# A change to a kernel

A Trainium2 kernel in raw Bass. Each change is traced through the code before it is run; then its result is given, and at the end why.

## The inputs

From the reference program:

~~~python
kernel_name = 'mk_seq_preln_d2_jaxref_r8_3b0ab9'
~~~

The reference program's inputs, by name, type and shape:

~~~text
L0_attn_x: float32 [8, 256, 256]
L0_attn_w_qkv: float32 [256, 768]
L0_attn_w_out: float32 [256, 256]
L0_attn_q_gamma: float32 [16]
L0_attn_k_gamma: float32 [16]
L0_ffn_router_w: float32 [16, 256]
L0_ffn_router_bias: float32 [16]
L0_ffn_Wu: float32 [16, 256, 128]
L0_ffn_Wg: float32 [16, 256, 128]
L0_ffn_Wd: float32 [16, 128, 256]
L0_ffn_Su: float32 [1, 256, 256]
L0_ffn_Sg: float32 [1, 256, 256]
L0_ffn_Sd: float32 [1, 256, 256]
L1_attn_w_q: float32 [256, 256]
L1_attn_w_kv: float32 [32, 256]
L1_attn_w_proj: float32 [256, 256]
L1_attn_b_proj: float32 [256]
L1_ffn_router_w: float32 [256, 32]
L1_ffn_router_bias: float32 [32]
L1_ffn_w_gate: float32 [32, 256, 128]
L1_ffn_w_up: float32 [32, 256, 128]
L1_ffn_w_down: float32 [32, 128, 256]
L1_ffn_sw_gate: float32 [256, 256]
L1_ffn_sw_up: float32 [256, 256]
L1_ffn_sw_down: float32 [256, 256]
~~~

## The kernel

This version passes the check below. Parts that the changes do not touch are left out, as marked.

~~~python
# ... lines 1 to 4 stand in the diff
F32R = mybir.dt.float32r
I32 = mybir.dt.int32
ALU = mybir.AluOpType
ACT = mybir.ActivationFunctionType
AX_X = mybir.AxisListType.X
P = 128
H = 256
FC = H // P
B, N = 8, 256
T = B * N
NT = T // P
TB = N // P
NH, HD = 16, 16
PAIRS = NH // 2
STK = 4 * HD
QUADS = PAIRS // 2
TRI = N + P
HV = 32
HALF_HEADS = NH // 2
NEG = -1e30
LN_EPS = 1e-5
# ... lines 26 to 28 left out
BLK = 512
# ... lines 30 to 35 left out
EXPERTS = (16, 32)
TOPK = (2, 8)
PAD = 16
REGION = P + T
# ... lines 40 to 42 left out
def row_width(layer):
    return H + 2 * EXPERTS[layer]
# ... lines 45 to 54 left out
class Chain:
    def __init__(self, sem, per_round):
        self.sem, self.per_round = sem, per_round
# ... lines 58 to 63 left out
    def wait(self, eng):
        eng.wait_ge(self.sem, self.base + self.n)
    def end(self):
        assert self.n == self.per_round, (self.n, self.per_round)
def wait(eng, sem, value):
    if isinstance(value, int) and value <= 0:
        return
    eng.wait_ge(sem, value)
# ... lines 72 to 80 left out
def passed(eng, sem):
    eng.sem_inc(sem, 1)
def split_passes(hi_a, lo_a, hi_b, lo_b):
    return ((hi_a, hi_b), (hi_a, lo_b), (lo_a, hi_b))
def prepare(nc, env, x_tiles, plain, weights, rope, tri_dram, dram):
    ident, ident_r, mask_r, sel_head, half_neg = (
# ... lines 87 to 89 left out
    with semaphores(nc) as make_sem, ExitStack() as ctx:
# ... lines 91 to 149 left out
        def _(act):
            for (dram, *_), raw, sem in zip(weights, raws, loaded):
                act.dma_start(raw[:], dram).then_inc(sem, 16)
            for (_, _, hi, _), raw, sem in zip(weights, raws, loaded):
                act.wait_ge(sem, 16)
                nc.scalar.activation(hi[:], raw[:], ACT.Copy).then_inc(hi_done, 1)
        @block.vector
        def _(dve):
# ... lines 158 to 164 left out
            nc.vector.tensor_tensor(sel_head[:], head[:, 0].unsqueeze(2).to_broadcast([P, NH, P]),
                                    head[:, 1].unsqueeze(2).to_broadcast([P, NH, P]), ALU.add).then_inc(rounded, 1)
            for i, ((_, _, hi, lo), raw, sem) in enumerate(zip(weights, raws, loaded)):
                dve.wait_ge(sem, 16)
                dve.wait_ge(hi_done, i + 1)
                nc.vector.tensor_tensor(lo[:], raw[:], hi[:].bitcast(F32), ALU.subtract).then_inc(lo_done, 1)
            dve.wait_ge(rope_loaded, 32)
            dve.wait_ge(gamma_loaded, 32)
            for t in range(TB):
                nc.vector.tensor_tensor(tab_c[:, t], gam[:], cs[:, 0, t].unsqueeze(1).to_broadcast([P, 2, HD]),
                                        ALU.mult)
                for a, b in ((0, half), (half, 0)):
                    last = nc.vector.tensor_tensor(
                        tab_s[:, t, :, a:a + half], gam[:, :, b:b + half],
                        cs[:, 1, t, a:a + half].unsqueeze(1).to_broadcast([P, 2, half]), ALU.mult)
            last.then_inc(tables_done, 1)
            dve.wait_ge(tri_loaded, 16)
            nc.vector.tensor_copy(env["tri_r"][:], tri[:]).then_inc(tables_done, 1)
# ... lines 183 to 189 stand in the diff
        wts["qkv_hi"], wts["qkv_lo"], wts["out_hi"], wts["out_lo"], wts["tab_c"], wts["tab_s"])
    bias = wts.get("bias")
    multi = layer == 0
    NK = NH if multi else 1
    QK = (NH + NK) * HD
# ... lines 195 to 198 left out
    NQ, NV = 3, 4
# ... lines 200 to 202 left out
    rounds = range(-3, B + 3 if front is None else B + 4)
    def live(s):
        return 0 <= s < B
    gs = [f"group{i}" for i in range(NF)]
    def group_turns(first, end):
# ... lines 208 to 217 stand in the diff
    exp_scale = HD ** -0.5 if multi else 1.0
    pre = f"a{layer}_"
    with semaphores(nc) as make_sem, ExitStack() as ctx:
        def sb(name, shape, dt=F32):
            return ctx.enter_context(nc.sbuf_tensor(pre + name, shape, dt))
        def pb(name, shape):
            return ctx.enter_context(nc.psum_tensor(pre + name, shape, F32))
        def sem(name):
            return make_sem(pre + name)
        stats = sb("stats", [P, TB, 6])
        mv = sb("mv", [P, TB, 2])
        var_eps = sb("var_eps", [P, TB])
# ... lines 230 to 255 stand in the diff
        probs = sb("probs", [P, NPB, 2, TRI])
        av_sb = [sb(f"av_sb{i}", [P, 2, N]) for i in range(2)]
        recip = sb("recip", [P, 2, TB, HALF_HEADS])
# ... lines 259 to 264 stand in the diff
            E = EXPERTS[layer]
            rows, xT, place_at, cum = front["rows"], front["xT"], front["place_at"], front["cum"]
            router, router_bias, const = front["router"], front["router_bias"], front["const"]
            tri_r, ones_r = env["tri_r"], env["ones_r"]
# ... lines 269 to 289 left out
            chosen_both = sb("chosen_both", [P, E])
            chT = sb("chT", [E, TB, P], F32R)
# ... lines 292 to 297 stand in the diff
        ps_p = pb("ps_p", [P, 512])
        t_out = [sem(f"t_out{i}") for i in range(2)]
        y_ready = sem("y_ready")
        yT_ps = sem("yT_ps")
# ... lines 302 to 305 left out
        var_ready = sem("var_ready")
        rstd_ready = sem("rstd_ready")
# ... lines 308 to 328 left out
        out_added = sem("out_added")
# ... lines 330 to 336 left out
        f_chT_ps = sem("f_chT_ps")
        f_ranks_ps = sem("f_ranks_ps")
# ... lines 339 to 344 stand in the diff
        waited_pool = sem("waited_pool")
        dve_ln = Chain(sem("dve_ln"), 1)
# ... lines 347 to 355 left out
        def turn_free(eng, name, s):
            wait(eng, t_out[bank(name, s)], place[name, s] // 2)
        def turn_done(eng, name, s):
            eng.wait_ge(t_out[bank(name, s)], place[name, s] // 2 + 1)
        def t_bank(name, s):
            return ps_t[bank(name, s)]
        def head_view(ap, t):
            return ap[:, t, :].rearrange("p (k h d) -> p k h d", k=2, d=HD)
        def table(tab, t, lo=0, hi=HD):
# ... lines 365 to 367 left out
        def copy_group(copy, s, i):
            t, g = divmod(i, NG)
            first, count, is_key = groups[g]
            src = t_bank(gs[i], s)[:, 0:count * P].rearrange("p (k n) -> p k n", n=P)
            cols = slice(t * P, (t + 1) * P)
            if is_key:
                at = first - PAIRS
# ... lines 375 to 377 left out
            last.then_inc(t_out[bank(gs[i], s)], 1)
# ... lines 379 to 392 left out
        def _(pe):
# ... lines 394 to 398 left out
                        last = nc.tensor.transpose(t_bank("yT", s)[:, c * N + t * P:c * N + (t + 1) * P],
                                                   y[:, t, c * P:(c + 1) * P], ident[:])
                last.then_inc(yT_ps, 1)
            def project(out, t, lo, hi, first):
                n = 0
                for c in range(FC):
                    for a, w in split_passes(yT_hi, yT_lo, wqkv_hi, wqkv_lo):
                        last = nc.tensor.matmul(out, a[:, c, t * P:(t + 1) * P], w[:, c, lo:hi],
                                                start=first and n == 0, stop=n == 3 * FC - 1,
                                                skip_group_check=True)
                        n += 1
                return last
# ... lines 411 to 427 left out
            def proj_group(s, n):
                i = group_order[n]
                t, g = divmod(i, NG)
                first, count, _ = groups[g]
# ... lines 432 to 461 left out
                    last = nc.tensor.transpose(t_bank("maxT", s)[:, i * P:(i + 1) * P].bitcast(F32R),
                                               max_stack[:, t].rearrange("p c h s -> p (c h s)"), ident_r[:])
                last.then_inc(maxT_ps, 1)
            def shifted_scores(s, j):
# ... lines 466 to 475 left out
                for hh, out in enumerate(banks):
                    last = nc.tensor.matmul(out[:, 0:TRI], sel_head[half_rows(hh), 2 * j + hh],
                                            maxT[half_rows(hh), 0:TRI], start=False, stop=True,
                                            skip_group_check=True)
# ... lines 480 to 498 left out
            def half_transpose(s, half):
                pe.wait_ge(av_out, 2 * s + half + 1)
                turn_free(pe, f"half{half}", s)
                for t in range(TB):
                    for g in range(2):
                        at = (2 * t + g) * P
# ... lines 505 to 540 left out
                        last = nc.tensor.transpose(t_bank("xT", m)[:, c * N + t * P:c * N + (t + 1) * P],
                                                   rows[:, TB * m + t, c * P:(c + 1) * P], ident[:])
# ... lines 543 to 548 left out
                        last = nc.tensor.matmul(t_bank("logits", m)[:, t * E:(t + 1) * E],
                                                xT[:, c, (TB * m + t) * P:(TB * m + t + 1) * P], router[:, c, :],
                                                start=t == 0 and c == 0, stop=c == FC - 1, skip_group_check=True)
# ... lines 552 to 556 left out
                    last = nc.tensor.transpose(t_bank("chT", m)[0:E, t * P:(t + 1) * P].bitcast(F32R),
                                               chosen_r[:, t], ident_r[:])
                last.then_inc(f_chT_ps, 1)
            def front_ranks(m):
# ... lines 561 to 569 left out
                nc.tensor.matmul(out[:, E:2 * E], ones_r[:], chosen_r[:, 0], start=False, stop=True,
                                 skip_group_check=True)
                for t in range(TB):
                    last = nc.tensor.matmul(out[:, (TB + t) * E:(TB + t + 1) * E], chT[:, t], tri_r[0:E, 0:E],
                                            start=False, stop=True, skip_group_check=True)
# ... lines 575 to 580 stand in the diff
                    if live(i):
                        scores(i, j)
# ... lines 583 to 613 left out
                    if j == 2 and fronted(i - 4):
# ... lines 615 to 620 stand in the diff
                act.wait_ge(yT_ps, s + 1)
# ... lines 622 to 625 left out
                nc.scalar.activation(yT_hi[:].rearrange("p c n -> p (c n)"), t_bank("yT", s)[:],
                                     ACT.Copy).then_inc(yT_hi_done, 1)
            def keep_qk(s, t):
                act.wait_ge(qk_ps, TB * s + t + 1)
                wait(act, rot_done, TB * (s - 1) + t + 1)
                if multi:
                    wait(act, ss_done, TB * (s - 1) + t + 1)
                    nc.scalar.activation(sq[:, t], ps_p[:, 0:QK], ACT.Square).then_inc(sq_done, 1)
                else:
                    wait(act, av_ps, QUADS * (s - NV + 1))
                    nc.scalar.activation(v[s % NV][:, t, 0, 0:HD], ps_p[:, QK:QK + VW], ACT.Copy)
                nc.scalar.activation(qk_raw[:, t], ps_p[:, 0:QK], ACT.Copy).then_inc(raw_done, 1)
            def copy_v(s):
# ... lines 639 to 641 left out
                wait(act, av_ps, QUADS * (s - NV + 1))
                nc.scalar.activation(v[s % NV][:, :, :, 0:HD],
                                     ps_p[:, 0:TB * VW].rearrange("p (t h d) -> p t h d", t=TB, d=HD),
                                     ACT.Copy).then_inc(v_done, 1)
            def stack_his(s, t):
# ... lines 647 to 649 left out
                nc.scalar.activation(k_stack(t)[:, :, :, 0], k_part(rotated, t),
                                     ACT.Copy).then_inc(stack_hi, 1)
# ... lines 652 to 666 left out
            def outputs(s, half):
                act.wait_ge(av_ps, QUADS * s + (half + 1) * QUADS // 2)
                wait(act, half_ps, 2 * s + half - 1)
                nc.scalar.activation(av_sb[half][:].rearrange("p g n -> p (g n)"), ps_av[:],
                                     ACT.Copy).then_inc(av_out, 1)
            def out_hi(s):
                act.wait_ge(oT_ps, s + 1)
                wait(act, out_ps, s)
                nc.scalar.activation(oT_hi[:].rearrange("p c n -> p (c n)"), t_bank("oT", s)[:],
                                     ACT.Copy).then_inc(oT_hi_done, 1)
            def ln_apply(s):
                if front is None:
                    return
                act.wait_ge(rstd_ready, s + 1)
                wait(act, yT_ps, s)
# ... lines 682 to 684 left out
                last.then_inc(y_ready, 1)
            def front_apply(m):
                act.wait_ge(f_rstd_ready, m + 1)
                for t in range(TB):
                    last = nc.scalar.activation(rows[:, TB * m + t, 0:H], x[:, TB * m + t], ACT.Identity,
                                                bias=f_shift[:, t:t + 1], scale=f_rstd[:, t:t + 1])
                last.then_inc(f_applied, 1)
            def front_xT(m):
                act.wait_ge(f_xT_ps, m + 1)
                nc.scalar.activation(xT[:, :, m * N:(m + 1) * N],
                                     t_bank("xT", m)[:].rearrange("p (c n) -> p c n", n=N),
                                     ACT.Copy).then_inc(t_out[bank("xT", m)], 1)
            def front_exp(m):
                act.wait_ge(f_logits_ps, m + 1)
                wait(act, f_scored, m)
                nc.scalar.activation(f_exp[:].rearrange("p t e -> p (t e)"), t_bank("logits", m)[:, 0:TB * E], ACT.Exp,
                                     scale=-1.0).then_inc(t_out[bank("logits", m)], 1)
            def front_chT(m):
                act.wait_ge(f_chT_ps, m + 1)
                wait(act, f_ranks_ps, m)
                nc.scalar.activation(chT[:].rearrange("e t p -> e (t p)"), t_bank("chT", m)[0:E, 0:TB * P],
# ... lines 706 to 715 stand in the diff
                            keep_group(done, n)
# ... lines 717 to 747 left out
        def _(dve):
            def ln_stats(s):
                dve_ln.start(s)
                wait(dve, y_ready, s)
# ... lines 752 to 767 left out
                nc.vector.tensor_tensor(yT_lo[:].rearrange("p c n -> p (c n)"), t_bank("yT", s)[:],
                                        yT_hi[:].rearrange("p c n -> p (c n)").bitcast(F32),
                                        ALU.subtract).then_inc(t_out[bank("yT", s)], 1)
# ... lines 771 to 856 left out
                nc.vector.tensor_tensor(oT_lo[:].rearrange("p c n -> p (c n)"), t_bank("oT", s)[:],
                                        oT_hi[:].rearrange("p c n -> p (c n)").bitcast(F32),
                                        ALU.subtract).then_inc(t_out[bank("oT", s)], 1)
# ... lines 860 to 931 left out
            def route_places(m):
# ... lines 933 to 936 left out
                nc.vector.tensor_tensor(cum[:], cum[:].bitcast(F32), chosen_both[:], ALU.add).then_inc(f_cum, 1)
# ... lines 938 to 942 left out
                last.then_inc(t_out[bank("ranks", m)], 1)
                turn_done(dve, "ranks", m)
                for t in range(TB):
                    last = nc.vector.max(place_top[:, t], places[:, t])
                step(last)
# ... lines 948 to 953 stand in the diff
                dve.wait_ge(bias_hi_done, 1)
                nc.vector.tensor_tensor(bias_lo[:], bias[0:1, :], bias_hi[:].bitcast(F32),
                                        ALU.subtract).then_inc(constants, 1)
                nc.vector.memset(group[:, :, GROUPS:], BIG)
                nc.vector.tensor_scalar(base_r[:], const[:, NT:NT + E].unsqueeze(1).to_broadcast([P, TB, E]),
                                        1.0 / P, None, ALU.mult).then_inc(constants, 1)
# ... lines 960 to 966 left out
            dve.wait_ge(constants, 1 if front is None else 3)
            nc.vector.tensor_copy(max_stack[:].rearrange("p t c h s -> p (t c h s)"),
                                  zero[:].to_broadcast([P, TB * P]))
            if front is not None:
                nc.vector.tensor_copy(cum[:], zero[:].to_broadcast([P, E])).then_inc(f_cum, 1)
# ... lines 972 to 974 left out
            for i in rounds:
                for j in range(PAIRS):
# ... lines 977 to 1012 left out
                    if j in (4, 6) and live(i + 2):
# ... lines 1014 to 1019 stand in the diff
            sp.wait_ge(env["late_loaded"], 16 * env["late_count"])
            if front is not None:
# ... lines 1022 to 1024 left out
        def _(pool):
            def ln_rstd(s):
                pool_ln.start(s)
                pool.wait_ge(var_ready, s + 1)
                wait(pool, y_ready, s)
                passed(pool, waited_pool)
                pool_ln.inc(nc.gpsimd.tensor_scalar(var_eps[:], mv[:, :, 1], LN_EPS, None, ALU.add))
                pool_ln.wait(pool)
                if front is None:
                    nc.gpsimd.tensor_tensor(rstd[:], var_eps[:], half_neg[:].to_broadcast([P, TB]),
                                            ALU.pow).then_inc(rstd_ready, 1)
# ... lines 1036 to 1039 left out
                nc.gpsimd.tensor_tensor(shift[:], neg_mean[:], rstd[:], ALU.mult).then_inc(rstd_ready, 1)
            def front_rstd(m):
# ... lines 1042 to 1044 left out
                passed(pool, waited_pool)
# ... lines 1046 to 1051 left out
                nc.gpsimd.tensor_tensor(f_shift[:], f_neg_mean[:], f_rstd[:], ALU.mult).then_inc(f_rstd_ready, 1)
            def ln_apply(s):
                if front is not None:
                    return
                pool.wait_ge(rstd_ready, s + 1)
                wait(pool, yT_ps, s)
# ... lines 1058 to 1061 left out
                nc.gpsimd.tensor_tensor(y[:], y[:], rstd[:].unsqueeze(2).to_broadcast([P, TB, H]),
                                        ALU.mult).then_inc(y_ready, 1)
            def turn_cos(s, t):
# ... lines 1065 to 1067 left out
                passed(pool, waited_pool)
# ... lines 1069 to 1073 left out
            def turn_sin(s, t):
                half = HD // 2
                for a, b in ((0, half), (half, 0)):
# ... lines 1077 to 1080 left out
                    else:
                        last = nc.gpsimd.tensor_tensor(all_heads(rot_s, t)[:, :, a:a + half],
                                                       all_heads(qk_raw, t)[:, :, b:b + half],
                                                       all_heads(tab_s, t)[:, :, a:a + half], ALU.mult)
                pool_rot.inc(last)
            def turn_sum(s, t):
                if not multi:
                    wait(pool, stack_lo, TB * (s - 1) + t + 1)
# ... lines 1089 to 1094 stand in the diff
                diagonal = probs[:, j % NPB].rearrange("p h (a k) -> p h a k", k=P)
                for a in (0, 2):
# ... lines 1097 to 1101 left out
            for i in rounds:
                for j in range(PAIRS):
# ... lines 1104 to 1108 left out
                    if live(i + 2):
# ... lines 1110 to 1118 left out
                        if j == 7:
                            turn_sum(i + 2, 1)
# ... lines 1121 to 1126 stand in the diff
                            if scattered % (TB * TOPK[layer]) == 0:
                                pool.wait_ge(f_placed, m + 1)
# ... lines 1129 to 1132 left out
def gates_top2(nc, dve, sb, ch, shifted, exp_done, logits, bias, gates, expo, chosen, E):
# ... lines 1134 to 1148 left out
    nc.vector.tensor_tensor(expo[:], logits, bc(lmax[:]), ALU.subtract).then_inc(shifted, 1)
    for t in range(NT):
        last = nc.vector.max(top[:, t], biased[:, t, 0:E])
# ... lines 1152 to 1154 left out
        last = nc.vector.match_replace(replaced[:, t], in_to_replace=top[:, t], in_values=biased[:, t],
                                       imm_value=-BIG)
# ... lines 1157 to 1168 left out
def scatter_rows(nc, front, layer, n):
    t, k = divmod(n, TOPK[layer])
    nc.gpsimd.indirect_dma_start(
# ... lines 1172 to 1181 stand in the diff
    dest_base = const[:, 0:NT]
    region_base = const[:, NT:NT + E]
    expert_col = const[0:E, NT + E:NT + E + 1]
    region_col = const[0:E, NT + E + 1:NT + E + 2]
    before = const[0:E, NT + E + 2:NT + E + 2 + E]
    block_row = const[0:E, NT + 2 * E + 2:NT + 2 * E + 2 + NB]
    U1, U2, D = 0, P, 4 * P
    with semaphores(nc) as make_sem, ExitStack() as ctx:
        def sb(name, shape, dt=F32):
            return ctx.enter_context(nc.sbuf_tensor(pre + name, shape, dt))
        def pb(name, shape):
# ... lines 1193 to 1205 stand in the diff
        place = sb("place", [P, NT, E])
        place_top = sb("place_top", [P, NT, 8])
# ... lines 1208 to 1220 left out
        ps_a = [pb(f"ps_a{i}", [P, BLK]) for i in range(2)]
        ps_b = [pb(f"ps_b{i}", [P, BLK]) for i in range(2)]
# ... lines 1223 to 1241 stand in the diff
        rank_ps = sem("rank_ps")
        count_ps = sem("count_ps")
# ... lines 1244 to 1261 left out
        def _(sp):
            sp.dma_start(ws[:], w_shared.rearrange("h p n -> p h n")).then_inc(shared_loaded, 16)
            for q in range(4):
                part = slice(q * E // 4, (q + 1) * E // 4)
                sp.dma_start(wres[:, part], w_all[part].rearrange("e p n -> p e n")).then_inc(wres_loaded, 16)
# ... lines 1267 to 1281 stand in the diff
                for k in range(K):
                    n = t * K + k
                    wait(pool, scattered[n % 2], 16 * (n // 2))
                    nc.gpsimd.indirect_dma_start(
                        out=rows[:, :], out_offset=bass.IndirectOffsetOnAxis(ap=place_at[:, t, k:k + 1], axis=0),
                        in_=X[:, t], in_offset=None).then_inc(scattered[n % 2], 16)
            for i in range(2):
# ... lines 1289 to 1310 stand in the diff
                if i == 0:
                    pe.wait_ge(shared_loaded, 16)
                wait(pe, hid_done, i - 1)
                for at, ps, done in ((U1, ps_a[p], a_ps), (U2, ps_b[p], b_ps)):
# ... lines 1315 to 1326 left out
            def ranks():
# ... lines 1328 to 1330 left out
                for t in range(NT - 1):
                    n = NT - 1 - t
                    last = nc.tensor.matmul(
                        ps_r[:, (t + 1) * E:NT * E].rearrange("p (t e) -> p t e", e=E), ones_r[:],
                        chosen_r[:, t].unsqueeze(1).to_broadcast([P, n, E]), start=False, stop=t == NT - 2,
                        skip_group_check=True)
# ... lines 1337 to 1341 left out
            def table():
                pe.wait_ge(blocks_done, 1)
                nc.tensor.matmul(ps_l[0:E, 8:9], before, blocks[:], start=True, stop=True,
                                 skip_group_check=True).then_inc(first_ps, 1)
                pe.wait_ge(lists_done, 1)
# ... lines 1347 to 1358 stand in the diff
            table()
            for i in range(NU):
                down(i)
                if i + 2 < NU:
# ... lines 1363 to 1372 stand in the diff
                act.wait_ge(a_ps, i + 1)
                wait(act, hid_done, i - 1)
                nc.scalar.activation(act_out[i % 2][:], ps_a[i % 2][:], ACT.Silu).then_inc(act_done, 1)
        @block.vector
        def _(dve):
# ... lines 1378 to 1414 stand in the diff
            chosen_f = chosen_r[:].bitcast(F32)
            steps = gates_top2(nc, dve, sb, chain, shifted, scored, logits, bias, gates, scores, chosen, E)
# ... lines 1417 to 1426 left out
            nc.vector.tensor_tensor(dests, order[cur][:, :, PAD - 1:PAD - 1 + E],
                                    dest_base.unsqueeze(2).to_broadcast([P, NT, E]), ALU.add).then_inc(rows_done, 1)
# ... lines 1429 to 1450 left out
            nc.vector.tensor_tensor(lists[:, NB:2 * NB], owned[:], start[:], ALU.mult).then_inc(lists_done, 1)
# ... lines 1452 to 1465 left out
def finish(nc, env, layer, moe, dram, front):
    x, ident, tab, wres = env["x"], env["ident"], env["tab"], env["wres"]
    ones_r = env["ones_r"]
    const, xT, cum, ws = moe["const"], front["xT"], front["cum"], front["ws"]
    w_all = dram["experts"]
    E, K, NB = EXPERTS[layer], TOPK[layer], block_count(layer)
# ... lines 1472 to 1474 left out
    before = const[0:E, NT + E + 2:NT + E + 2 + E]
    block_row = const[0:E, NT + 2 * E + 2:NT + 2 * E + 2 + NB]
    U1, U2, D = 0, P, 4 * P
    with semaphores(nc) as make_sem, ExitStack() as ctx:
        def sb(name, shape, dt=F32):
            return ctx.enter_context(nc.sbuf_tensor(pre + name, shape, dt))
        def pb(name, shape):
            return ctx.enter_context(nc.psum_tensor(pre + name, shape, F32))
        def sem(name):
            return make_sem(pre + name)
# ... lines 1485 to 1496 left out
        ps_a = [pb(f"ps_a{i}", [P, BLK]) for i in range(2)]
        ps_b = [pb(f"ps_b{i}", [P, BLK]) for i in range(2)]
        ps_d = pb("ps_d", [P, TPB, H])
        ps_l = pb("ps_l", [P, 512])
# ... lines 1501 to 1532 left out
        def _(pe):
# ... lines 1534 to 1550 left out
            def table():
                nc.tensor.matmul(ps_l[0:E, 0:2], cum[:], ones_r[:, 0:2], start=True, stop=True,
                                 skip_group_check=True).then_inc(count_ps, 1)
                pe.wait_ge(blocks_done, 1)
                nc.tensor.matmul(ps_l[0:E, 8:9], before, blocks[:], start=True, stop=True,
                                 skip_group_check=True).then_inc(first_ps, 1)
                pe.wait_ge(lists_done, 1)
                nc.tensor.matmul(ps_r[:, 0:2 * NB], ones[:], lists[:], start=True, stop=True,
                                 skip_group_check=True).then_inc(tab_ps, 1)
# ... lines 1560 to 1609 left out
def expert_blocks(nc, env, layer, dram, out=None, front=None):
    x, ident, tab, wres = env["x"], env["ident"], env["tab"], env["wres"]
    rows, parts = dram["rows"], dram["parts"]
    E, K, RW, NB = EXPERTS[layer], TOPK[layer], row_width(layer), block_count(layer)
# ... lines 1614 to 1616 left out
    with semaphores(nc) as make_sem, ExitStack() as ctx:
        def sb(name, shape, dt=F32):
            return ctx.enter_context(nc.sbuf_tensor(pre + name, shape, dt))
        def pb(name, shape):
            return ctx.enter_context(nc.psum_tensor(pre + name, shape, F32))
        def sem(name):
            return make_sem(pre + name)
        xg = [sb(f"xg{i}", [P, RW]) for i in range(NX)]
        dest = [sb(f"dest{i}", [P, 1], I32) for i in range(NY)]
        xT = [sb(f"xT{i}", [P, H]) for i in range(2)]
# ... lines 1627 to 1641 left out
        xT_done = sem("xT_done")
# ... lines 1643 to 1658 left out
        def _(sp):
            at = []
# ... lines 1661 to 1742 left out
        def _(dve):
# ... lines 1744 to 1764 left out
            for t in range(NT):
# ... lines 1766 to 1772 left out
                nc.vector.tensor_tensor(x[:, t], part[:, 0:H], x[:, t], ALU.add).then_inc(summed, 1)
# ... lines 1774 to 1784 left out
def layers(nc, a, out):
    with ExitStack() as ctx:
        def sb(name, shape, dt=F32, to=ctx):
            return to.enter_context(nc.sbuf_tensor(name, shape, dt))
        env = {
            "x": sb("x", [P, NT, H]), "ident": sb("ident", [P, P]), "half_neg": sb("half_neg", [P, 1]),
            "tri_r": sb("tri_r", [P, P], F32R), "ones_r": sb("ones_r", [P, P], F32R),
            "tab": sb("tab", [1, 2 * max(block_count(layer) for layer in range(2))], I32),
        }
        dram = [{
            "rows": nc.dram_tensor(f"rows{layer}", (E * REGION, row_width(layer)), F32).ap(),
            "parts": nc.dram_tensor(f"parts{layer}", (T * TOPK[layer], H), F32).ap(),
# ... lines 1797 to 1799 left out
        moe = []
        for layer, E in enumerate(EXPERTS):
            cols = a[f"moe_const{layer}"].shape[1]
            m = {"router": sb(f"router{layer}", [P, FC, E]), "router_bias": sb(f"router_bias{layer}_sb", [P, E]),
                 "const": sb(f"moe_const{layer}_sb", [P, cols])}
            plain += [(m["router"][:], a[f"router{layer}"].rearrange("(c p) n -> p c n", p=P)),
                      (m["router_bias"][:], a[f"router_bias{layer}"].partition_broadcast(P)),
                      (m["const"][:], a[f"moe_const{layer}"])]
# ... lines 1808 to 1820 stand in the diff
            w["tab_s"] = sb(f"tab_s{layer}", tab_shape, F32, to)
            for name, cols in (("qkv", 3 * H if layer == 0 else H + 2 * HD), ("out", H)):
                hi, lo = (sb(f"{name}{layer}_{part}", [P, FC, cols], F32R, to) for part in ("hi", "lo"))
# ... lines 1824 to 1826 left out
        env["empty"] = sb("empty", [P, max(row_width(0), row_width(1))], F32, attn0)
        plain += [(wts[1]["bias"][:], a["b_proj"].partition_broadcast(P)),
                  (wts[1]["tab_c"][:], a["xpos_cos"].rearrange("(t p) n -> p t n", p=P)),
                  (wts[1]["tab_s"][:], a["xpos_sin"].rearrange("(t p) n -> p t n", p=P))]
# ... lines 1831 to 1842 stand in the diff
                     "place_at": sb("f_place_at", [P, NT, 8], I32, late), "cum": sb("f_cum", [P, E], F32R, late),
                     "router": moe[1]["router"], "router_bias": moe[1]["router_bias"], "const": moe[1]["const"],
                     "table": dram[1]["rows"],
# ... lines 1846 to 1848 left out
            env["wres"] = sb("wres1", [P, E, WCOLS], F32, late)
# ... lines 1850 to 1879 left out
def place_constants(layer):
    import numpy as np
    E, K, NB = EXPERTS[layer], TOPK[layer], block_count(layer)
# ... lines 1883 to 1921 left out
~~~

## The check

Each version is built for the chip and then run in the instruction-level simulator with its race detector on. The run must end, and the outputs must be finite and agree with the reference within bounds. A version can fail by a data race, a semaphore race, a deadlock, NaN or inf, wrong values, a read of memory that it has not written, or a refusal by the build. The simulator fills memory that was never written with NaN and refuses most reads of bytes that still belong to an earlier tile.

## Change 1, to the kernel above

~~~diff
--- before.py
+++ after.py
@@ -1,4 +1,5 @@
 from contextlib import ExitStack, contextmanager
+import math
 import concourse.bass as bass
 from concourse import mybir
 F32 = mybir.dt.float32
@@ -183,7 +184,7 @@
             dve.wait_ge(tables_done, 2)
             dve.wait_ge(lo_done, len(weights))
             dve.wait_ge(rounded, 1)
-def attention(nc, env, layer, wts, front=None):
+def attention(nc, env, layer, wts, front=None, ahead_of_moe=None):
     x, ident, ident_r, mask_r, sel_head, half_neg = (
         env["x"], env["ident"], env["ident_r"], env["mask_r"], env["sel_head"], env["half_neg"])
     wqkv_hi, wqkv_lo, wout_hi, wout_lo, tab_c, tab_s = (
@@ -208,10 +209,18 @@
         return [(gs[group_order[n]], 1) for j in range(first, end) for n in group_slots[j]]
     def front_turn(name, lag):
         return [] if front is None else [(name, lag)]
+    moe_pe = {} if ahead_of_moe is None else {
+        (B, 2): ["x0"], (B, 3): ["x1"], (B, 4): ["l0", "x2"], (B, 5): ["l1", "x3"], (B, 6): ["l2"], (B, 7): ["x4", "l3"],
+        (B + 1, 0): ["x5", "l4"], (B + 1, 1): ["l5"], (B + 1, 3): ["x6"], (B + 1, 5): ["l6"], (B + 2, 2): ["x7"],
+        (B + 2, 3): ["l7"]}
+    moe_stats_at = [] if ahead_of_moe is None else [(B, m) for m in range(B - 2)] + [(B + 1, 0), (B + 2, 0)]
+    def moe_turns(i, first, end):
+        return [(name, int(name[1]) - i) for j in range(first, end) for name in moe_pe.get((i, j), [])]
     turns = [(name, i + lag) for i in rounds for name, lag in (
-        [("maxT", -1), ("yT", 2)] + front_turn("chT", -4) + [("half1", -2)] + group_turns(0, 3)
-        + front_turn("ranks", -4) + [("oT", -2)] + group_turns(3, 5) + front_turn("xT", -3) + group_turns(5, 6)
-        + front_turn("logits", -3) + group_turns(6, 7) + [("half0", -1)] + group_turns(7, 8)) if live(i + lag)]
+        [("maxT", -1), ("yT", 2)] + moe_turns(i, 0, 2) + front_turn("chT", -4) + [("half1", -2)] + group_turns(0, 3)
+        + moe_turns(i, 2, 3) + front_turn("ranks", -4) + [("oT", -2)] + group_turns(3, 5) + moe_turns(i, 3, 6)
+        + front_turn("xT", -3) + group_turns(5, 6) + front_turn("logits", -3) + group_turns(6, 7) + [("half0", -1)]
+        + moe_turns(i, 6, 8) + group_turns(7, 8)) if live(i + lag)]
     place = {turn: n for n, turn in enumerate(turns)}
     def bank(name, s):
         return place[name, s] % 2
@@ -230,26 +239,40 @@
         rstd = sb("rstd", [P, TB])
         neg_mean = sb("neg_mean", [P, TB])
         shift = sb("shift", [P, TB])
-        y = sb("y", [P, TB, H])
+        if ahead_of_moe is None:
+            homes = {}
+        else:
+            m_rows, m_xT, m_logits = ahead_of_moe["rows"], ahead_of_moe["xT"], ahead_of_moe["logits"]
+            held_rows, held_xT = m_rows[:].rearrange("p t n -> p (t n)"), m_xT[:].rearrange("p c n -> p (c n)")
+            homes = {"qk_raw": (held_rows, 0), "rot_c": (held_rows, TB * QK), "rot_s": (held_rows, 2 * TB * QK),
+                     "masked": (held_rows, 3 * TB * QK), "rotated": (held_xT, 0),
+                     "sq": (held_xT, TB * QK), "y": (held_xT, 2 * TB * QK), "v0": (held_xT, 2 * TB * QK + TB * H)}
+        def wide(name, shape):
+            if name not in homes:
+                return sb(name, shape)
+            home, at = homes[name]
+            flat, names = home[:, at:at + math.prod(shape[1:])], "abc"[:len(shape) - 1]
+            return flat.rearrange(f"p ({' '.join(names)}) -> p {' '.join(names)}", **dict(zip(names, shape[1:])))
         yT_hi = sb("yT_hi", [P, FC, N], F32R)
+        y = wide("y", [P, TB, H])
         yT_lo = sb("yT_lo", [P, FC, N], F32R)
-        sq = sb("sq", [P, TB, QK])
+        sq = wide("sq", [P, TB, QK])
         ss = sb("ss", [P, TB, NH + NK])
         ss_eps = sb("ss_eps", [P, TB, NH + NK])
         rs = sb("rs", [P, TB, NH + NK])
         rs_step = sb("rs_step", [P, TB, NH + NK])
-        qk_raw = sb("qk_raw", [P, TB, QK])
-        rot_c = sb("rot_c", [P, TB, QK])
-        rot_s = sb("rot_s", [P, TB, QK])
-        rotated = sb("rotated", [P, TB, QK])
+        qk_raw = wide("qk_raw", [P, TB, QK])
+        rot_c = wide("rot_c", [P, TB, QK])
+        rot_s = wide("rot_s", [P, TB, QK])
+        rotated = wide("rotated", [P, TB, QK])
         pieces = NH // 2 + (NK // 2 if multi else 1)
         stack = sb("stack", [P, TB, pieces * P], F32R)
         qT = [sb(f"qT{i}", [P, PAIRS, N], F32R) for i in range(NQ)]
         kT = [sb(f"kT{i}", [P, PAIRS if multi else 1, N], F32R) for i in range(NQ)]
         zero = sb("zero", [P, 1])
-        v = [sb(f"v{i}", [P, TB, NK, HV]) for i in range(NV)]
+        v = [wide(f"v{i}", [P, TB, NK, HV]) for i in range(NV)]
         ahead = sb("ahead", [P, TRI])
-        masked = sb("masked", [P, 2, 2, TRI])
+        masked = wide("masked", [P, 2, 2, TRI])
         neg_max = sb("neg_max", [P, TB, NH])
         max_stack = sb("max_stack", [P, TB, 2, 2 * NH, 2], F32R)
         maxT = sb("maxT", [P, TRI], F32R)
@@ -259,6 +282,11 @@
         o = sb("o", [P, TB, NH, HD])
         oT_hi = sb("oT_hi", [P, FC, N], F32R)
         oT_lo = sb("oT_lo", [P, FC, N], F32R)
+        if ahead_of_moe is not None:
+            m_stats = sb("m_stats", [P, NT, 6])
+            m_mv = sb("m_mv", [P, NT, 2])
+            m_var_eps = sb("m_var_eps", [P, NT])
+            m_rstd = sb("m_rstd", [P, NT])
         if front is not None:
             bias_hi = sb("bias_hi", [1, H], F32R)
             bias_lo = sb("bias_lo", [1, H], F32R)
@@ -292,6 +320,7 @@
             base_r = sb("base_r", [P, TB, E], F32R)
             places = sb("place", [P, TB, E])
             place_top = sb("place_top", [P, TB, 8])
+        m_E = EXPERTS[0]
         ring = pb("ring", [P, 4, 512])
         ps_av = pb("ps_av", [P, 512])
         ps_t = [pb(f"ps_t{i}", [P, 512]) for i in range(2)]
@@ -339,6 +368,13 @@
         f_cum = sem("f_cum")
         f_placed = sem("f_placed")
         shared_loaded = sem("shared_loaded")
+        m_stats_done = sem("m_stats_done")
+        m_var_ready = sem("m_var_ready")
+        m_eps_done = sem("m_eps_done")
+        m_rstd_ready = sem("m_rstd_ready")
+        m_applied = sem("m_applied")
+        m_xT_ps = sem("m_xT_ps")
+        m_logits_ps = sem("m_logits_ps")
         bias_hi_done = sem("bias_hi_done")
         constants = sem("constants")
         waited_dve = sem("waited_dve")
@@ -575,6 +611,24 @@
                 last.then_inc(f_ranks_ps, 1)
             def fronted(m):
                 return front is not None and live(m)
+            def moe_transpose(m):
+                pe.wait_ge(m_applied, m + 1)
+                turn_free(pe, f"x{m}", m)
+                for c in range(FC):
+                    for t in range(TB):
+                        last = nc.tensor.transpose(t_bank(f"x{m}", m)[:, c * N + t * P:c * N + (t + 1) * P],
+                                                   m_rows[:, TB * m + t, c * P:(c + 1) * P], ident[:])
+                last.then_inc(m_xT_ps, 1)
+            def moe_logits(m):
+                turn_done(pe, f"x{m}", m)
+                turn_free(pe, f"l{m}", m)
+                for t in range(TB):
+                    for c in range(FC):
+                        last = nc.tensor.matmul(t_bank(f"l{m}", m)[:, t * m_E:(t + 1) * m_E],
+                                                m_xT[:, c, (TB * m + t) * P:(TB * m + t + 1) * P],
+                                                ahead_of_moe["router"][:, c, :], start=t == 0 and c == 0,
+                                                stop=c == FC - 1, skip_group_check=True)
+                last.then_inc(m_logits_ps, 1)
             pe.wait_ge(constants, 2 if front is None else 4)
             for i in rounds:
                 for j in range(PAIRS):
@@ -615,6 +669,11 @@
                         front_ranks(i - 4)
                     if j == 6 and live(i - 1):
                         half_transpose(i - 1, 0)
+                    for name in moe_pe.get((i, j), []):
+                        if name[0] == "x":
+                            moe_transpose(int(name[1]))
+                        else:
+                            moe_logits(int(name[1]))
         @block.scalar
         def _(act):
             def y_hi(s):
@@ -706,10 +765,25 @@
                                      ACT.Copy).then_inc(t_out[bank("chT", m)], 1)
             def fronted(m):
                 return front is not None and live(m)
+            def moe_xT(m):
+                act.wait_ge(m_xT_ps, m + 1)
+                nc.scalar.activation(m_xT[:, :, m * N:(m + 1) * N],
+                                     t_bank(f"x{m}", m)[:].rearrange("p (c n) -> p c n", n=N),
+                                     ACT.Copy).then_inc(t_out[bank(f"x{m}", m)], 1)
+            def moe_keep_logits(m):
+                act.wait_ge(m_logits_ps, m + 1)
+                nc.scalar.activation(m_logits[:, TB * m:TB * (m + 1)].rearrange("p t e -> p (t e)"),
+                                     t_bank(f"l{m}", m)[:, 0:TB * m_E],
+                                     ACT.Copy).then_inc(t_out[bank(f"l{m}", m)], 1)
             if front is not None:
                 nc.scalar.activation(bias_hi[:], bias[0:1, :], ACT.Copy).then_inc(bias_hi_done, 1)
             for i in rounds:
                 for j in range(PAIRS):
+                    for name in moe_pe.get((i, j - 1) if j else (i - 1, PAIRS - 1), []):
+                        if name[0] == "x":
+                            moe_xT(int(name[1]))
+                        else:
+                            moe_keep_logits(int(name[1]))
                     done = i if j == 0 else i + 1
                     if live(done):
                         for n in copy_slots[j]:
@@ -948,6 +1022,21 @@
                 nc.vector.tensor_copy(place_at[:, TB * m:TB * (m + 1)], place_top[:]).then_inc(f_placed, 1)
             def fronted(m):
                 return front is not None and live(m)
+            def moe_stats(m):
+                dve.wait_ge(out_added, m + 1)
+                for t in range(TB * m, TB * m + TB):
+                    last = nc.vector.bn_stats(m_stats[:, t], x[:, t])
+                last.then_inc(m_stats_done, 1)
+                dve.wait_ge(m_stats_done, m + 1)
+                for t in range(TB * m, TB * m + TB):
+                    last = nc.vector.bn_aggr(m_mv[:, t], m_stats[:, t])
+                last.then_inc(m_var_ready, 1)
+            def moe_apply(m):
+                dve.wait_ge(m_rstd_ready, m + 1)
+                for t in range(TB * m, TB * m + TB):
+                    last = nc.vector.tensor_scalar(m_rows[:, t, 0:H], x[:, t], m_mv[:, t, 0:1], m_rstd[:, t:t + 1],
+                                                   ALU.subtract, ALU.mult)
+                last.then_inc(m_applied, 1)
             ln_stats(0)
             if front is not None:
                 dve_route.start(0)
@@ -1014,6 +1103,10 @@
                         sum_squares(i + 2, (j - 4) // 2)
                     if j == 6 and live(i + 2):
                         rms_rstd(i + 2)
+                    if (i, j) in moe_stats_at:
+                        moe_stats(moe_stats_at.index((i, j)))
+                    if (i, j - 1) in moe_stats_at:
+                        moe_apply(moe_stats_at.index((i, j - 1)))
             dve.wait_ge(out_added, B)
         @block.sync
         def _(sp):
@@ -1089,6 +1182,13 @@
                 pool_rot.wait(pool)
                 nc.gpsimd.tensor_tensor((rot_c if multi else rotated)[:, t], rot_c[:, t], rot_s[:, t],
                                         ALU.add).then_inc(rot_done, 1)
+            def moe_rstd(m):
+                two = slice(TB * m, TB * m + TB)
+                pool.wait_ge(m_var_ready, m + 1)
+                nc.gpsimd.tensor_scalar(m_var_eps[:, two], m_mv[:, two, 1], LN_EPS, None, ALU.add).then_inc(m_eps_done, 1)
+                pool.wait_ge(m_eps_done, m + 1)
+                nc.gpsimd.tensor_tensor(m_rstd[:, two], m_var_eps[:, two], half_neg[:].to_broadcast([P, TB]),
+                                        ALU.pow).then_inc(m_rstd_ready, 1)
             def cut(s, j):
                 pool.wait_ge(exp_done, PAIRS * s + j + 1)
                 passed(pool, waited_pool)
@@ -1121,6 +1221,8 @@
                             pool_rot.end()
                     if live(i - 1):
                         cut(i - 1, j)
+                    if (i, j) in moe_stats_at:
+                        moe_rstd(moe_stats_at.index((i, j)))
                     if front is not None and (i, j) >= (4, 4):
                         for _ in range(2 if i <= B else 1):
                             m = scattered // (TB * TOPK[layer])
@@ -1172,10 +1274,11 @@
         out=front["table"][:, :],
         out_offset=bass.IndirectOffsetOnAxis(ap=front["place_at"][:, t, k:k + 1], axis=0),
         in_=front["rows"][:, t], in_offset=None).then_inc(front["scattered"][n % IN_FLIGHT], 16)
-def dispatch(nc, env, layer, moe, dram):
-    x, ident, half_neg, tab, wres = env["x"], env["ident"], env["half_neg"], env["tab"], env["wres"]
+def dispatch(nc, env, layer, moe, dram, ready):
+    x, tab, wres = env["x"], env["tab"], env["wres"]
+    X, xT, logits = ready["rows"], ready["xT"], ready["logits"][:]
     tri_r, ones_r = env["tri_r"], env["ones_r"]
-    const, bias, router = moe["const"], moe["router_bias"], moe["router"]
+    const, bias = moe["const"], moe["router_bias"]
     rows, w_all, w_shared = dram["rows"], dram["experts"], dram["shared"]
     E, K, RW, NB = EXPERTS[layer], TOPK[layer], row_width(layer), block_count(layer)
     pre = f"d{layer}_"
@@ -1193,13 +1296,7 @@
             return ctx.enter_context(nc.psum_tensor(pre + name, shape, F32))
         def sem(name):
             return make_sem(pre + name)
-        X = sb("rows", [P, NT, RW])
-        xT = sb("xT", [P, FC, T])
         ws = sb("ws", [P, 2, WCOLS])
-        stats = [sb(f"stats{i}", [P, TB, 6]) for i in range(2)]
-        mv = [sb(f"mv{i}", [P, TB, 2]) for i in range(2)]
-        var_eps = [sb(f"var_eps{i}", [P, TB]) for i in range(2)]
-        rstd = [sb(f"rstd{i}", [P, TB]) for i in range(2)]
         scores = sb("scores", [P, NT, E])
         chosen_r = sb("chosen_r", [P, NT, E], F32R)
         order = [sb(f"order{i}", [P, NT, PAD + E]) for i in range(2)]
@@ -1223,19 +1320,8 @@
         ps_d = pb("ps_d", [P, TPB, H])
         ps_l = pb("ps_l", [P, 512])
         ps_r = pb("ps_r", [P, 512])
-        logits = ps_l[:, 0:NT * E].rearrange("p (t e) -> p t e", e=E)
         shared_loaded = sem("shared_loaded")
         wres_loaded = sem("wres_loaded")
-        stats_done = sem("stats_done")
-        var_ready = sem("var_ready")
-        eps_done = sem("eps_done")
-        rstd_ready = sem("rstd_ready")
-        y_ready = sem("y_ready")
-        yT_ps = sem("yT_ps")
-        xT_done = sem("xT_done")
-        l_ps = sem("l_ps")
-        waited_dve = sem("waited_dve")
-        waited_pool = sem("waited_pool")
         shifted = sem("shifted")
         scored = sem("scored")
         chosen_done = sem("chosen_done")
@@ -1267,15 +1353,6 @@
             sp.wait_ge(wres_loaded, 64)
         @block.gpsimd
         def _(pool):
-            for s in range(B):
-                p = s % 2
-                pool.wait_ge(var_ready, s + 1)
-                wait(pool, y_ready, s - 1)
-                passed(pool, waited_pool)
-                nc.gpsimd.tensor_scalar(var_eps[p][:], mv[p][:, :, 1], LN_EPS, None, ALU.add).then_inc(eps_done, 1)
-                pool.wait_ge(eps_done, s + 1)
-                nc.gpsimd.tensor_tensor(rstd[p][:], var_eps[p][:], half_neg[:].to_broadcast([P, TB]),
-                                        ALU.pow).then_inc(rstd_ready, 1)
             pool.wait_ge(rows_done, 1)
             pool.wait_ge(placed, 1)
             for t in range(NT):
@@ -1289,22 +1366,6 @@
                 pool.wait_ge(scattered[i], 16 * K * NT // 2)
         @block.tensor
         def _(pe):
-            def transpose(s):
-                pe.wait_ge(y_ready, s + 1)
-                wait(pe, xT_done, s - 1)
-                for c in range(FC):
-                    for t in range(TB):
-                        last = nc.tensor.transpose(ps_a[s % 2][:, c * N + t * P:c * N + (t + 1) * P],
-                                                   X[:, TB * s + t, c * P:(c + 1) * P], ident[:])
-                last.then_inc(yT_ps, 1)
-            def project(s):
-                pe.wait_ge(xT_done, s + 1)
-                for t in range(TB * s, TB * s + TB):
-                    for c in range(FC):
-                        last = nc.tensor.matmul(ps_l[:, t * E:(t + 1) * E], xT[:, c, t * P:(t + 1) * P],
-                                                router[:, c, :], start=t == 0 and c == 0, stop=c == FC - 1,
-                                                skip_group_check=True)
-                last.then_inc(l_ps, 1)
             def up(i):
                 half, blk = divmod(i, NBLK)
                 p, tokens = i % 2, slice(blk * BLK, (blk + 1) * BLK)
@@ -1347,12 +1408,6 @@
                 pe.wait_ge(placed, 1)
                 nc.tensor.matmul(ps_r[:, 0:2 * NB], ones[:], lists[:], start=True, stop=True,
                                  skip_group_check=True).then_inc(tab_ps, 1)
-            transpose(0)
-            for s in range(B):
-                if s + 1 < B:
-                    transpose(s + 1)
-                project(s)
-            pe.wait_ge(xT_done, B)
             up(0)
             up(1)
             ranks()
@@ -1363,10 +1418,6 @@
                     up(i + 2)
         @block.scalar
         def _(act):
-            for s in range(B):
-                act.wait_ge(yT_ps, s + 1)
-                nc.scalar.activation(xT[:, :, s * N:(s + 1) * N],
-                                     ps_a[s % 2][:].rearrange("p (c n) -> p c n", n=N), ACT.Copy).then_inc(xT_done, 1)
             act.wait_ge(shifted, 1)
             nc.scalar.activation(scores[:], scores[:], ACT.Exp).then_inc(scored, 1)
             for i in range(NU):
@@ -1378,37 +1429,10 @@
             def step(ins):
                 chain.inc(ins)
                 chain.wait(dve)
-            def statistics(s):
-                p = s % 2
-                wait(dve, y_ready, s - 1)
-                for t in range(TB):
-                    last = nc.vector.bn_stats(stats[p][:, t], x[:, TB * s + t])
-                last.then_inc(stats_done, 1)
-                dve.wait_ge(stats_done, s + 1)
-                passed(dve, waited_dve)
-                for t in range(TB):
-                    last = nc.vector.bn_aggr(mv[p][:, t], stats[p][:, t])
-                last.then_inc(var_ready, 1)
-            def apply(s):
-                p = s % 2
-                dve.wait_ge(rstd_ready, s + 1)
-                for t in range(TB):
-                    last = nc.vector.tensor_scalar(X[:, TB * s + t, 0:H], x[:, TB * s + t], mv[p][:, t, 0:1],
-                                                   rstd[p][:, t:t + 1], ALU.subtract, ALU.mult)
-                last.then_inc(y_ready, 1)
             chain.start(0)
             nc.vector.memset(ones[:], 1.0)
             for o in order:
                 step(nc.vector.memset(o[:, :, 0:PAD], 0.0))
-            statistics(0)
-            statistics(1)
-            apply(0)
-            for s in range(B):
-                if s + 1 < B:
-                    apply(s + 1)
-                if s + 2 < B:
-                    statistics(s + 2)
-            dve.wait_ge(l_ps, B)
             chosen = order[0][:, :, PAD:PAD + E]
             gates = X[:, :, H:RW].rearrange("p t (e two) -> p t e two", two=2)[:, :, :, 0]
             dests = X[:, :, H:RW].rearrange("p t (e two) -> p t e two", two=2)[:, :, :, 1].bitcast(I32)
@@ -1808,13 +1832,17 @@
             moe.append(m)
         env["x_loaded"] = ctx.enter_context(nc.semaphore("x_loaded"))
         env["late_loaded"] = ctx.enter_context(nc.semaphore("late_loaded"))
-        attn1, attn0 = ExitStack(), ExitStack()
+        attn1, attn0, moe0 = ExitStack(), ExitStack(), ExitStack()
         env["ident_r"] = sb("ident_r", [P, P], F32R, attn1)
         env["mask_r"] = sb("mask_r", [P, P], F32R, attn1)
         env["sel_head"] = sb("sel_head", [P, NH, P], F32R, attn1)
         wts, weights = [{}, {}], []
         wts[1]["bias"] = sb("bias", [P, H], F32, attn1)
         for layer, to in ((1, attn1), (0, attn0)):
+            if layer == 0:
+                shared = {"rows": sb("m_rows", [P, NT, row_width(0)], F32, moe0), "xT": sb("m_xT", [P, FC, T], F32, moe0),
+                          "logits": sb("m_logits", [P, NT, EXPERTS[0]], F32, moe0),
+                          "router": moe[0]["router"]}
             w = wts[layer]
             tab_shape = [P, TB, 2, HD] if layer == 0 else [P, TB, H + HD]
             w["tab_c"] = sb(f"tab_c{layer}", tab_shape, F32, to)
@@ -1831,12 +1859,13 @@
         env["late_count"] = len(plain) + len(EXPERTS)
         prepare(nc, env, a["x"].rearrange("b (t p) n -> p (b t) n", p=P), plain, weights, (a["rope_cos"], a["rope_sin"], a["q_gamma"], a["k_gamma"],
                                           wts[0]["tab_c"], wts[0]["tab_s"]), a["tri"], dram)
-        attention(nc, env, 0, wts[0])
+        attention(nc, env, 0, wts[0], ahead_of_moe=shared)
         attn0.close()
         with nc.sbuf_tensor("wres0", [P, EXPERTS[0], WCOLS], F32) as wres:
             env["wres"] = wres
-            dispatch(nc, env, 0, moe[0], dram[0])
+            dispatch(nc, env, 0, moe[0], dram[0], shared)
             expert_blocks(nc, env, 0, dram[0])
+        moe0.close()
         E = EXPERTS[1]
         with ExitStack() as late:
             front = {"rows": sb("f_rows", [P, NT, row_width(1)], F32, late), "xT": sb("f_xT", [P, FC, T], F32, late),
~~~

### Trace

1. The hunks in order.
 - `import math`, used by `wide`.
 - `attention` gains `ahead_of_moe`, and `dispatch` gains `ready`.
 - `moe_pe` and `moe_turns` insert turns `x0..x7` and `l0..l7` into the rotation over `ps_t[0..1]` and `t_out[0..1]`.
 - `homes`/`wide` place `qk_raw`, `rot_c`, `rot_s`, `masked` inside `m_rows`, and `rotated`, `sq`, `y`, `v0` inside `m_xT`.
 - New SBUF `m_stats`, `m_mv`, `m_var_eps`, `m_rstd`, and seven semaphores.
 - PE gains `moe_transpose` and `moe_logits`. ACT gains `moe_xT` and `moe_keep_logits`. DVE gains `moe_stats` and `moe_apply`. Pool gains `moe_rstd`.
 - `dispatch` loses its LN, transpose, projection and their semaphores. It takes `rows`, `xT` and `logits` from `ready`.
 - `layers` allocates the shared tensors on `moe0`, passes `shared`, and closes `moe0` after `expert_blocks`.

2. Do the homes fit? QK = 32*16 = 512, so TB*QK = 1024. `m_rows` has 16*288 = 4608 elements: `qk_raw` 0..1023, `rot_c` 1024..2047, `rot_s` 2048..3071, `masked` (2*2*384 = 1536) 3072..4607. The fit is exact. `m_xT` has 2*2048 = 4096: `rotated` 0..1023, `sq` 1024..2047, `y` 2048..2559, `v0` (2*16*32 = 1024) 2560..3583. All are in bounds, disjoint and F32.

3. Can the new tenant write over live data? `moe_apply(m)` runs at (8, m+1) for m = 0..5, at (9,1) for 6 and at (10,1) for 7. It writes 576m..576m+543 less the gap. `turn_sum(i + 2, 1)` ends the rotation of s=7 in round 5, so `qk_raw`, `rot_c` and `rot_s` are old. m=5 reaches 3072 at (8,6), while `scores(i, j)` needs `live(i)`, last i=7. `moe_xT(0)` writes `m_xT` 0..255 and 2048..2303 after `m_xT_ps`, which comes after `m_applied`. `v0` last serves s=4, and m=2 is the first to reach it, in round 8. Some readers are in omitted lines. The printed schedule leaves at least most of a round between the tenants, and nothing contradicts it.

4. Turn order. Round 8 gives maxT7, half1(6), x0, oT(6), x1, l0, x2, l1, x3, half0(7), l2, x4, l3. On PE, `if j == 6 and live(i - 1): half_transpose(i - 1, 0)` stands before the new loop, so half0 precedes l2 as listed. `front_ranks` is at j == 2 near the end of the body, and `ranks` precedes `oT` in the list, so oT lies at j >= 3. x0 at the end of (8,2) is therefore before it.
 Round 9 lists x5, l4, l5, then half1(7), which needs half1 at j = 2. Its guard is left out. half0 at j = 6 and four pairs of spacing fit that, but do not prove it. Round 10 has only x7 and l7.

5. Can the four engines block each other? x0 at PE (8,2) needs `m_applied` 1 from DVE (8,1), which needs `m_rstd_ready` 1 from Pool (8,0), behind `cut(7, 0)` and `exp_done` 57.
 Middle trip: l4 at (9,0) needs `turn_done` of x4. ACT does `moe_xT(4)` at the start of its (9,0), because `(i - 1, PAIRS - 1)` is (8,7).
 Last trip: apply 7 at DVE (10,1), x7 at PE (10,2), `moe_xT(7)` at ACT (10,3), l7 at PE (10,3), kept at ACT (10,4). `m=7` also needs `out_added` 8 before (10,0) ends. That DVE slot is left out, and `rounds` reaching B+2 agrees with it. No cycle is visible.

6. The new statistics chain. `bn_stats` waits on `out_added`, `bn_aggr` on `m_stats_done`, Pool on `m_var_ready`, its `pow` on `m_eps_done`, and DVE on `m_rstd_ready`. Each same-engine read-after-write has its semaphore, as the Trainium skill's VectorE page requires when it says the DRAIN does not make such a read safe. Pool touches only SBUF here, so its lack of a PSUM path does not matter.

7. `moe_logits` has three operands that need an owner.
 - The PSUM bank is guarded by `turn_free(pe, f"l{m}", m)`.
 - `m_xT` is guarded by `turn_done(pe, f"x{m}", m)`, since ACT increments `t_out` on that copy.
 - The third is `ahead_of_moe["router"][:, c, :]`, which is `moe[0]["router"]`. Who writes it, and what makes PE wait?

8. The writer: `plain += [(m["router"][:], a[f"router{layer}"]...)`. `plain` goes to `prepare`, and `env["late_count"] = len(plain) + len(EXPERTS)` counts those DMAs on `late_loaded`. The printed wait is in the attention's sync block: `sp.wait_ge(env["late_loaded"], 16 * env["late_count"])`. So these loads are deliberately allowed to remain in flight past `prepare` and through `attention`. They are collected only by SP before that block ends.
 Before the change the first reader of layer 0's router was `project(s)` in `dispatch`, in the following block, after that SP wait. The printed waits ahead of the new matmul are `constants` at the head of PE, `m_applied`, and `t_out`. All are raised by DVE or ACT, and none of the printed ones descends from `late_loaded`. `x_loaded` is a different semaphore.

9. Could time close it? l0 is issued in round 8, long after the loads start, so the bytes are probably present and values may be right. Elapsed time is no order. The Trainium skill's DMA page says the ordering an author has is the completion semaphore at its full increment, and that completion is not FIFO per issuing engine. Here a wait on another DMA's semaphore does not cover this one. SP's wait does not reach PE inside the block, since the diff adds nothing from SP to PE. The read of `router` by the l0 matmul at (8,4) is unordered with the DMA write, on every schedule. Omitted lines of `prepare` could hold another `late_loaded` wait, but the SP wait in `attention` would then be pointless.

10. The remaining places. The final `moe_keep_logits(7)` increments `t_out`, and no printed line waits for it. `dispatch` then reads `logits` and dropped `dve.wait_ge(l_ps, B)`. Whether the block's end drains ACT is not shown, so this is a second, weaker exposure. `x7` is covered by `turn_done` in `moe_logits(7)`.

11. Space: the held tensors add 18432 + 16384 + 1024 = 35840 bytes, and the homes give back 18432 + 14336 = 32768. With 640 bytes of statistics, attention 0 grows by 3712. `expert_blocks` for layer 0 now keeps the 35840 bytes live, but its total cannot be formed from the printed lines.

12. Weighing. First is the router read in `moe_logits`, ahead of any wait on `late_loaded`: a certain missing order between a DMA write and a PE read, found by the race detector although the values would likely be right. Next is the unwaited last logits copy. A turn-order deadlock, from an unseen half1 slot, and a space refusal are only possible. The forecast is a data race on layer 0's router in SBUF.

Verdict before the run: it fails with a data race (chance of passing: 13 in 100).

### Result

The version failed with a data race.

~~~text
RaceCondition: Single-core race (core 0)
READ(router0) without proper synchronization with prior op WRITE(router0) that updates late_loaded to 16, but this READ only waited on late_loaded >= 0. The prior op is SDMA packets on HWDGE queue of SP (qSPDynamicHW) engines 0,1,2,3,4,5,6,7,8,9,10,11,12,13,14,15 (#5 on engine 0).
Prior Instruction I-57 :  SP DMACopy out=[dt.float32@router0_set:[[32, 128], [16, 2], [1, 16]]] in=[dt.float32@in_router0_set:[[16, 128], [2048, 2], [1, 16]]] queue=qSPDynamicHW mode=Copy oob_is_err=True cce_op=AluOpType.bypass single_packet=False ant_dge_precooked=True  update:S[late_loaded]+=16
Current Instruction I-2305 :  PE Matmult wait:S[a0_t_out1]>=51 out=[dt.float32@a0_ps_t1_set:[[512, 128], [1, 16]]] in=[dt.float32@router0_set:[[32, 128], [1, 16]], dt.float32@m_xT_set:[[4096, 128], [1, 128]]] start_tensor_calc=True stop_tensor_calc=False tile_size=(128, 128) tile_position=(0, 0) 
~~~

## Trying a fix

Steps 8 and 9 found this fault: I-57 is SP's `router0` load on `late_loaded`; I-2305 is a `moe_logits` matmul whose `t_out1` wait covers no load. PE needs the full late count before its first router read. Step 10's unwaited final logits copy is mended too.

~~~diff
--- before.py
+++ after.py
@@ -621,4 +621,6 @@
                 last.then_inc(m_xT_ps, 1)
             def moe_logits(m):
+                if m == 0:
+                    pe.wait_ge(env["late_loaded"], 16 * env["late_count"])
                 turn_done(pe, f"x{m}", m)
                 turn_free(pe, f"l{m}", m)
@@ -1109,4 +1111,6 @@
                         moe_apply(moe_stats_at.index((i, j - 1)))
             dve.wait_ge(out_added, B)
+            if ahead_of_moe is not None:
+                turn_done(dve, "l7", B - 1)
         @block.sync
         def _(sp):
~~~

PE's first `moe_logits` now waits for every counted late load, and program order covers the later seven. SP already waits for the same total, so it should be reachable. The `l7` turn is the last in the list, so DVE's new wait ends with ACT's final copy. Neither wait takes space. The main risk is another race among the shared homes, whose readers are partly left out, hidden until now by the first stop. Chance of passing: 70 in 100.

The patched version passed the check.

The run confirms that PE's wait on the full late count closes the reported read; the patched version was not run on a chip. This hunk cures the fault and keeps the moved projection. PE's `moe_logits(0)` now waits for all late loads, not only `router0`, because they share one semaphore. This run proves neither the need of the DVE wait for `l7` nor step 10's exposure.

## Why change 1 failed

The deciding rule is in the Trainium skill's DMA page: the ordering an author has is the completion semaphore at its full increment. The full count matters because the loads share one semaphore, and a smaller value does not show which has landed.

Before the change the first reader was `project(s)` in `dispatch`, after the attention block containing SP's wait on that count.

On a chip nothing orders the pair either, though the load has likely landed by round 8. Actual harm was not run.

The trace in hindsight. The forecast before the first run was right. Steps 7 to 9 decided it: they followed the router operand to `plain`, `late_count` and the SP wait.

Step 8's "All are raised by DVE or ACT" rests partly on left-out lines for `constants`: neither of its two increments for layer 0 is printed, since the printed ones belong to the `front` case. Step 9's remark on a further wait in `prepare` was a guess; `late_loaded >= 0` in the message excludes one covering this read. Step 8's list of printed waits ahead of the matmul leaves out `av_out`, for which `half_transpose` makes PE wait in earlier rounds; ACT raises it, so the conclusion stands.

The patched version keeps the turn order, the shared homes and the allocations, so its pass settles the doubts in steps 3, 4, 5 and 11 for the check.

To carry over. When work moves into an earlier block, list every operand, constant weights included, and find the DMA completion wait that formerly stood before its first reader. If nothing orders the moved reader after that wait any more, it needs another order after the load's completion, such as a wait of its own for the full count, or a wait on a semaphore that is raised behind such a wait.
